# A change to a kernel

A Trainium2 kernel in Tile for eight cores. Each change is traced through the code before it is run; then its result is given, and at the end why.

## The inputs

From the reference program:

~~~python
kernel_name = 'mk_conv_preact_d1_conv_nchw256_d2cb5a'
_drawn_inputs = setup_float32
def setup_float32(seed: int = 0):
    np.random.seed(seed)
    _w = jnp.asarray
    def _rec_inputs():
        import jax
        import jax.numpy as jnp
        _gk = jax.random.key(0)
        x = -0.0003957 + 1 * jax.random.normal(jax.random.fold_in(_gk, 1), (16, 256, 56, 56), jnp.float32)
        return x
    x = _rec_inputs()
    def _L0_conv_setup():
        import jax, jax.numpy as jnp
        import numpy as np
        DIM, K, B, H, W = (256, 7, 16, 56, 56)
        EPS = 1e-05
        def _conv(x, w, pad, groups=1):
            return jax.lax.conv_general_dilated(x, w, window_strides=(1, 1), padding=[(pad, pad), (pad, pad)], dimension_numbers=('NCHW', 'OIHW', 'NCHW'), feature_group_count=groups)
        def _bn(x, g, b, m, v):
            scale = g / jnp.sqrt(v + EPS)
            bias = b - m * scale
            return x * scale[None, :, None, None] + bias[None, :, None, None]
        def _silu(x):
            return x * jax.nn.sigmoid(x)
        key = jax.random.key(0)
        ks = jax.random.split(key, 12)
        f = lambda k_, shp, s=0.05: jax.random.normal(k_, shp, jnp.float32) * s
        d = {'x': jax.random.normal(ks[0], (B, DIM, H, W), jnp.float32), 'w3': f(ks[1], (DIM, DIM, 3, 3)), 'g1': 1.0 + f(ks[2], (DIM,)), 'b1': f(ks[3], (DIM,)), 'm1': f(ks[4], (DIM,)), 'v1': jax.random.uniform(ks[4], (DIM,), jnp.float32) + 0.5, 'w1': f(ks[5], (DIM, DIM, 1, 1)), 'g2': 1.0 + f(ks[6], (DIM,)), 'b2': f(ks[7], (DIM,)), 'm2': f(ks[8], (DIM,)), 'v2': jax.random.uniform(ks[8], (DIM,), jnp.float32) + 0.5, 'dw7': f(ks[9], (DIM, 1, 7, 7)), 'dwk': f(ks[10], (DIM, 1, K, K)), 'g3': 1.0 + f(ks[11], (DIM,)), 'b3': f(ks[11], (DIM,)), 'm3': f(ks[11], (DIM,)), 'v3': jax.random.uniform(ks[11], (DIM,), jnp.float32) + 0.5}
        return d
    _L0_conv_all = _L0_conv_setup()
    _L0_conv_in = {k: v for k, v in _L0_conv_all.items() if k in ('w3', 'g1', 'b1', 'm1', 'v1', 'w1', 'g2', 'b2', 'm2', 'v2', 'dw7', 'dwk', 'g3', 'b3', 'm3', 'v3', )}
    del _L0_conv_all
    return {
        "x": x,
        "L0_conv_w3": _L0_conv_in["w3"],
        "L0_conv_g1": _L0_conv_in["g1"],
        "L0_conv_b1": _L0_conv_in["b1"],
        "L0_conv_m1": _L0_conv_in["m1"],
        "L0_conv_v1": _L0_conv_in["v1"],
        "L0_conv_w1": _L0_conv_in["w1"],
        "L0_conv_g2": _L0_conv_in["g2"],
        "L0_conv_b2": _L0_conv_in["b2"],
        "L0_conv_m2": _L0_conv_in["m2"],
        "L0_conv_v2": _L0_conv_in["v2"],
        "L0_conv_dw7": _L0_conv_in["dw7"],
        "L0_conv_dwk": _L0_conv_in["dwk"],
        "L0_conv_g3": _L0_conv_in["g3"],
        "L0_conv_b3": _L0_conv_in["b3"],
        "L0_conv_m3": _L0_conv_in["m3"],
        "L0_conv_v3": _L0_conv_in["v3"],
    }
def setup_float32(seed=0):
    import zlib
    import numpy as np
    out = dict(_drawn_inputs(seed))
    spreads = {}
    factors = {'L0_conv_b1': 3.752,
     'L0_conv_m1': 3.216,
     'L0_conv_g2': 3.666,
     'L0_conv_b2': 3.26,
     'L0_conv_m2': 3.269,
     'L0_conv_b3': 3.17,
     'L0_conv_m3': 3.018}
    for name, (base, spread) in spreads.items():
        noise = np.random.default_rng([zlib.crc32(name.encode()), seed]).standard_normal(out[name].shape)
        drawn = base * np.exp(spread * noise) if base else spread * noise
        out[name] = jnp.asarray(drawn.astype(out[name].dtype))
    for name, factor in factors.items():
        out[name] = (out[name] * factor).astype(out[name].dtype)
    return out
def setup_inputs():
    return {k: jnp.asarray(v).astype(jnp.bfloat16) for k, v in setup_float32(0).items()}
~~~

## The kernel

This version passes the check below.

~~~python
import concourse.tile as tile
from concourse import mybir, bass
from concourse.libnrt import PhysicalAddress
from concourse.masks import make_identity
from concourse.replica_groups import get_dma_mask_from_physical, logical_to_physical_core_id
BF = mybir.dt.bfloat16
F32 = mybir.dt.float32
HF = mybir.dt.float16
ET = mybir.EngineType
AF = mybir.ActivationFunctionType
ALU = mybir.AluOpType
HW = 3136
W = 56
PW = 62
NB = 7
BW = NB * W
CHUNKS = [(0, 2), (2, 2), (4, 2), (6, 1)]
PAR = ["g1", "b1", "m1", "v1", "g2", "b2", "m2", "v2", "g3", "b3", "m3", "v3"]
GI = [[3, -2, -2, 1, 1, 0], [0, -2, 2, 2, -2, 0], [0, -2, -2, 4, 4, 12]]
def input_shard_spec():
    return {"x": (("core_a", "core_b", "hbm"), None, None, None)}
def arm_route(arm):
    rank = arm.logical % 8
    lead = (arm.logical - rank) % 128
    pd = logical_to_physical_core_id(lead, arm.node_id_4, trn_type="TRN2")
    return rank, PhysicalAddress.from_phys(pd), get_dma_mask_from_physical(arm.pa.phys, pd)
def kernel(tc, ins, outs):
    nc = tc.nc
    out = outs[0]
    x = ins["x"]
    p_ = {k[len("L0_conv_"):]: v for k, v in ins.items() if k.startswith("L0_conv_")}
    outv = out.rearrange("n c h w -> n c (h w)")
    xv = x.rearrange("n (b p) h w -> p n b (h w)", p=128)
    units = [(i, b) for i in range(2) for b in range(2)]
    NC = len(CHUNKS)
    NP = len(units) * NC
    gat = [nc.dram_tensor(f"gat{k}", [8, 128, CHUNKS[k % NC][1] * 8 * W], BF, kind="Internal") for k in range(NP)]
    Z = nc.dram_tensor("ztab", [256, 147], BF, kind="Internal")
    with tc.sbuf_pool(name="const", bufs=1) as cp, \
            tc.sbuf_pool(name="stacks", bufs=2) as sp, \
            tc.sbuf_pool(name="small", bufs=4) as wp, \
            tc.sbuf_pool(name="evp", bufs=8) as ep, \
            tc.sbuf_pool(name="dnp", bufs=1) as dnp, \
            tc.psum_pool(name="psd", bufs=2) as psd, \
            tc.psum_pool(name="psw", bufs=2) as psw:
        xt = {u: cp.tile([128, HW], BF, name=f"xt{u[0]}{u[1]}") for u in units}
        xn = cp.tile([128, 14, NB, PW], BF, name="xn")
        Vb = [cp.tile([128, 6, 58, 14], HF, name=f"V{b}") for b in range(3)]
        V = {(0, 0): Vb[0], (0, 1): Vb[1], (1, 0): Vb[2], (1, 1): Vb[0]}
        wU = cp.tile([128, 2, 2, 3, 6, 128], HF, name="wU")
        wD = cp.tile([112, 32, 8, 56], BF, name="wD")
        dpl = [cp.tile([128, 6, 28, 14], HF, name=f"dpl{h}") for h in range(2)]
        d4 = cp.tile([128, 3, 392], HF, name="d4")
        tt = cp.tile([128, 6, 392], HF, name="tt")
        rcv = {c: cp.tile([128, 7, CHUNKS[c][1] * 8 * W], BF, name=f"rcv{c}") for c in (3,)}
        par = cp.tile([128, 12, 2], BF, name="par")
        setup = tc.sbuf_pool(name="setup", bufs=1)
        su = setup.__enter__()
        idn = su.tile([128, 3, 6, 128], HF, name="idn")
        first = tc.sbuf_pool(name="first", bufs=1)
        su0 = first.__enter__()
        kn = su0.tile([128, 2, 2, 49], BF, name="kn")
        kz = su0.tile([128, 2, 147], BF, name="kz")
        ident = su0.tile([128, 128], BF, name="ident")
        w3r = [p.tile([128, 2304], BF, name=f"w3r{m}") for m, p in enumerate((su0, su))]
        w1r = [p.tile([128, 256], BF, name=f"w1r{m}") for m, p in enumerate((su0, su))]
        half = HW // 2
        def load_params(eng, qs):
            for n in range(3):
                for q in qs:
                    eng.dma_start(out=par[:, 4 * n + q, :], in_=p_[PAR[4 * n + q]].rearrange("(b p) -> p b", p=128))
        order = tc.manual_schedule(engines={ET.SP, ET.PE, ET.DVE, ET.Activation, ET.Pool})
        order.__enter__()
        for n, k in enumerate(("dw7", "dwk")):
            nc.sync.dma_start(out=kn[:, n], in_=p_[k].rearrange("(b p) o kh kw -> p b (o kh kw)", p=128))
        nc.scalar.dma_start(out=xt[0, 0][:, 0:half], in_=xv[:, 0, 0, 0:half])
        nc.scalar.dma_start(out=xt[0, 0][:, half:HW], in_=xv[:, 0, 0, half:HW])
        load_params(nc.sync, (3,))
        nc.sync.dma_start(out=w3r[0][:], in_=p_["w3"][0:128].rearrange("o i kh kw -> o (i kh kw)"))
        nc.sync.dma_start(out=w1r[0][:], in_=p_["w1"][0:128].rearrange("o i kh kw -> o (i kh kw)"))
        make_identity(nc, ident[:])
        load_params(nc.gpsimd, (0,))
        G = cp.tile([128, 128], F32, name="G")
        nc.gpsimd.memset(G[:], 0.125)
        g3d = G[:].rearrange("p (a c) -> p a c", c=8)
        nc.gpsimd.affine_select(out=g3d, in_=g3d, compare_op=ALU.is_ge, fill=0.0, base=0,
                                pattern=[[-8, 16], [0, 8]], channel_multiplier=1)
        nc.gpsimd.affine_select(out=g3d, in_=g3d, compare_op=ALU.is_ge, fill=0.0, base=7,
                                pattern=[[8, 16], [0, 8]], channel_multiplier=-1)
        mh = cp.tile([128, 8], F32, name="mh")
        nc.gpsimd.memset(mh[:], -0.5)
        nc.gpsimd.memset(xn[:, :, :, 0:3], 0.0)
        nc.gpsimd.memset(xn[:, :, :, 59:62], 0.0)
        nc.gpsimd.memset(xn[:, 0:3, 0, :], 0.0)
        nc.gpsimd.memset(xn[:, 11:14, 6, :], 0.0)
        nc.vector.memset(kz[:], 0.0)
        nc.vector.memset(wD[:, 0:16].bitcast(F32), 0.0)
        warm = wp.tile([128, 1], F32, name="warm")
        nc.scalar.activation(out=warm[:], in_=ident[:, 0:1], func=AF.Silu)
        for kw_ in range(3):
            for v in range(6):
                nc.scalar.mul(out=idn[:, kw_, v, :], in_=ident[:], mul=float(GI[kw_][v]))
        def late_setup():
            for h in range(2):
                nc.gpsimd.memset(dpl[h][:, 0, :, 0:1], 0.0)
                nc.gpsimd.memset(dpl[h][:, 5, :, 13:14], 0.0)
            for b in range(3):
                nc.gpsimd.memset(Vb[b][:, :, 0:1, :], 0.0)
                nc.gpsimd.memset(Vb[b][:, :, 57:58, :], 0.0)
        def later_setup():
            load_params(nc.gpsimd, (1, 2))
            nc.gpsimd.memset(wD[:, 16:32].bitcast(F32), 0.0)
        def stats_a(i, b, between=None, lo=0, hi=7, st=None):
            if st is None:
                st = wp.tile([128, 7, 6], F32, name="st")
            for c in range(lo, hi):
                nc.vector.bn_stats(out=st[:, c, :], in_=xt[i, b][:, c * 448:(c + 1) * 448])
                if between:
                    between.get(c, lambda: None)()
            if hi < 7:
                return st
            mv = wp.tile([128, 2], F32, name="mv")
            nc.vector.bn_aggr(out=mv[:], in_=st[:])
            nc.vector.scalar_tensor_tensor(out=mv[:, 1:2], in0=mv[:, 0:1], scalar=mv[:, 0:1], in1=mv[:, 1:2],
                                           op0=ALU.mult, op1=ALU.add)
            return mv
        def stats_b(mv, fill=None, fill2=None):
            ps = psw.tile([128, BW], F32, name="psw")
            nc.tensor.matmul(ps[:, 0:2], lhsT=G[:], rhs=mv[:], start=True, stop=True)
            if fill:
                fill()
            gm = wp.tile([128, 2], F32, name="gm")
            nc.vector.tensor_copy(out=gm[:], in_=ps[:, 0:2])
            vg = wp.tile([128, 1], F32, name="vg")
            nc.vector.tensor_mul(out=vg[:], in0=gm[:, 0:1], in1=gm[:, 0:1])
            nc.vector.tensor_scalar(out=vg[:], in0=vg[:], scalar1=gm[:, 1:2], scalar2=-1.0, op0=ALU.subtract, op1=ALU.mult)
            nc.vector.tensor_scalar(out=vg[:], in0=vg[:], scalar1=0.0, scalar2=1e-5, op0=ALU.max, op1=ALU.add)
            rstd = wp.tile([128, 1], F32, name="rstd")
            nc.gpsimd.tensor_tensor(out=rstd[:], in0=vg[:], in1=mh[:, 0:1], op=ALU.pow)
            if fill2:
                fill2()
            nb = wp.tile([128, 1], F32, name="nb")
            nc.vector.tensor_scalar(out=nb[:], in0=gm[:, 0:1], scalar1=rstd[:], scalar2=-1.0, op0=ALU.mult, op1=ALU.mult)
            return rstd[:], nb[:]
        def normalise(i, b, eng=nc.gpsimd):
            rstd, nb = nrm[i, b]
            x3 = xt[i, b][:].rearrange("p (k r w) -> p r k w", k=NB, r=8)
            for o_, i_ in ((xn[:, 3:11, :, 3:59], x3),
                           (xn[:, 0:3, 1:7, 3:59], x3[:, 5:8, 0:6, :]),
                           (xn[:, 11:14, 0:6, 3:59], x3[:, 0:3, 1:7, :])):
                eng.tensor_scalar(out=o_, in0=i_, scalar1=rstd, scalar2=nb, op0=ALU.mult, op1=ALU.add)
        def stack(i, b):
            t = sp.tile([112, 16, NB, PW], BF, name="stk")
            for g in range(16):
                nc.sync.dma_start(out=t[:, g].rearrange("p k w -> p (k w)"),
                                  in_=xn[8 * g:8 * g + 8].rearrange("p r k w -> p (r k w)"))
            stk[i, b] = t
        def dw_table():
            nc.vector.tensor_add(out=kz[:, :, 49:98], in0=kn[:, 0], in1=kn[:, 1])
            nc.sync.dma_start(out=Z[:, :].rearrange("(b p) f -> p b f", p=128), in_=kz[:])
        def dw_weights(b):
            z = Z[:, :]
            for c in range(8):
                src = bass.AP(z.tensor, (128 * b + c) * 147, [[7, 14], [8 * 147, 16], [1, 56]])
                nc.sync.dma_start(out=wD[14 * c:14 * c + 14, 16 * b:16 * b + 16, c, :], in_=src)
        ve = cp.tile([128, 3, 2], F32, name="ve")
        rs = cp.tile([128, 3, 2], F32, name="rs")
        sc = cp.tile([128, 3, 2], F32, name="sc")
        bi = cp.tile([128, 3, 2], F32, name="bi")
        b12 = cp.tile([128, 2], F32, name="b12")
        p4 = par[:].rearrange("p (n q) b -> p n q b", q=4)
        def bn_a():
            nc.vector.tensor_scalar(out=ve[:], in0=p4[:, :, 3, :], scalar1=1e-5, scalar2=None, op0=ALU.add)
            nc.gpsimd.tensor_tensor(out=rs[:], in0=ve[:], in1=mh[:, 0:6].rearrange("p (a b) -> p a b", b=2), op=ALU.pow)
        def bn_s():
            nc.vector.tensor_mul(out=sc[:], in0=rs[:], in1=p4[:, :, 0, :])
        def bn_b():
            nc.vector.tensor_mul(out=bi[:], in0=sc[:], in1=p4[:, :, 2, :])
            nc.vector.tensor_sub(out=bi[:], in0=p4[:, :, 1, :], in1=bi[:])
            nc.vector.tensor_add(out=b12[:], in0=bi[:, 0, :], in1=bi[:, 1, :])
        t1 = [p.tile([128, 256], F32, name=f"t1{m}") for m, p in enumerate((su0, su))]
        def dense_scale(m):
            hv = w3r[m][:].bitcast(HF)
            if m == 0:
                nc.scalar.mul(out=t1[m][:], in_=w1r[m][:], mul=sc[:, 1, m:m + 1])
                nc.scalar.mul(out=hv, in_=w3r[m][:], mul=sc[:, 0, m:m + 1])
            else:
                nc.vector.tensor_scalar(out=t1[m][:], in0=w1r[m][:], scalar1=sc[:, 1, m:m + 1], scalar2=None, op0=ALU.mult)
                nc.vector.tensor_scalar(out=hv, in0=w3r[m][:], scalar1=sc[:, 0, m:m + 1], scalar2=None, op0=ALU.mult)
        def dense_join(m):
            c3 = w3r[m][:].bitcast(HF).rearrange("p (i t) -> p i t", t=9)[:, :, 4]
            nc.vector.tensor_add(out=c3, in0=c3, in1=t1[m][:])
        def dense_weights(m, n):
            kb, kh = divmod(n, 3)
            s3 = w3r[m][:].bitcast(HF).rearrange("p (i t) -> p i t", t=9)
            ps = psd.tile([128, 3, 512], F32, name="psd")
            for kw_ in range(3):
                lt = s3[:, kb * 128:(kb + 1) * 128, kh * 3 + kw_]
                for h in range(2):
                    lo = 1 if (h == 0 and kw_ > 0) else 0
                    hi = 2 if (h == 1 and kw_ == 1) else 3
                    nc.tensor.matmul(ps[:, h, lo * 128:hi * 128], lhsT=lt, rhs=idn[:, kw_, h * 3 + lo:h * 3 + hi, :],
                                     start=kw_ == 0, stop=kw_ == 2)
            nc.scalar.mul(out=wU[:, m, kb, kh, :, :].rearrange("p (h v) o -> p h (v o)", h=2), in_=ps[:, 0:2, 0:384], mul=1.0 / 12.0)
        def planes(i, b, h, slot, parts=range(3), pool=True):
            rstd, nb = nrm[i, b]
            d = dpl[slot]
            x4 = xt[i, b][:, h * half:(h + 1) * half].rearrange("p (h t q) -> p h t q", h=28, q=4)
            io = [(d[:, 1:5].rearrange("p k h t -> p k (h t)"), x4.rearrange("p h t q -> p q (h t)")),
                  (d[:, 0, :, 1:14], x4[:, :, 0:13, 3]),
                  (d[:, 5, :, 0:13], x4[:, :, 1:14, 0])]
            for k in parts:
                if pool:
                    nc.gpsimd.tensor_scalar(out=io[k][0], in0=io[k][1], scalar1=rstd, scalar2=nb, op0=ALU.mult, op1=ALU.add)
                else:
                    nc.scalar.activation(out=io[k][0], in_=io[k][1], func=AF.Identity, bias=nb, scale=rstd)
        def transform(i, b, h, slot, part=None):
            D = dpl[slot][:].rearrange("p k h t -> p k (h t)")
            o = V[i, b][:, :, 1 + 28 * h:29 + 28 * h, :].rearrange("p v h t -> p v (h t)")
            sub, add, ts = nc.vector.tensor_sub, nc.vector.tensor_add, nc.vector.tensor_scalar
            if part == 1:
                return transform_out(o)
            ts(out=d4[:], in0=D[:, 0:3], scalar1=4.0, scalar2=None, op0=ALU.mult)
            sub(out=tt[:, 0:2], in0=D[:, 3:5], in1=d4[:, 1:3])
            sub(out=tt[:, 2:4], in0=D[:, 3:5], in1=D[:, 1:3])
            sub(out=tt[:, 4], in0=d4[:, 0], in1=d4[:, 2])
            ts(out=tt[:, 2], in0=tt[:, 2], scalar1=2.0, scalar2=None, op0=ALU.mult)
            sub(out=tt[:, 5], in0=D[:, 5], in1=D[:, 3])
            if part is None:
                transform_out(o)
        def transform_out(o):
            sub, add = nc.vector.tensor_sub, nc.vector.tensor_add
            add(out=o[:, 1:4:2], in0=tt[:, 1:4:2], in1=tt[:, 0:3:2])
            sub(out=o[:, 2:5:2], in0=tt[:, 1:4:2], in1=tt[:, 0:3:2])
            add(out=o[:, 0], in0=tt[:, 4], in1=tt[:, 3])
            nc.vector.scalar_tensor_tensor(out=o[:, 5], in0=tt[:, 2], scalar=-2.0, in1=tt[:, 5], op0=ALU.mult, op1=ALU.add)
        def dw_step(b, stk, Dn, j):
            ps = psw.tile([128, BW], F32, name="psw")
            for d in range(7):
                for h in range(2):
                    g = 2 * j + h
                    lt = wD[:, 16 * b + g].rearrange("p c (o k) -> p k (c o)", k=7)[:, d]
                    nc.tensor.matmul(ps[64 * h:64 * h + 64, :], lhsT=lt, rhs=stk[:, g, :, d:d + W],
                                     start=d == 0, stop=d == 6, tile_position=(0, 64 * h))
            ev = ep.tile([128, BW], BF, name="ev")
            nc.scalar.copy(out=ev[:], in_=ps[:])
            nc.sync.dma_start(out=Dn[16 * j:16 * j + 16].rearrange("p o f -> p (o f)"), in_=ev[:])
        nrm, stk, Dn = {}, {}, {}
        ch = {}
        dw_table()
        nc.sync.dma_start(out=xt[0, 1][:], in_=xv[:, 0, 1, :])
        dw_weights(0)
        mv = stats_a(0, 0, {4: bn_a, 6: bn_s})
        dense_scale(0)
        nrm[0, 0] = stats_b(mv)
        dense_join(0)
        normalise(0, 0, nc.vector)
        late_setup()
        stack(0, 0)
        nc.sync.dma_start(out=w3r[1][:], in_=p_["w3"][128:256].rearrange("o i kh kw -> o (i kh kw)"))
        nc.sync.dma_start(out=w1r[1][:], in_=p_["w1"][128:256].rearrange("o i kh kw -> o (i kh kw)"))
        for b in range(2):
            nc.sync.dma_start(out=xt[1, b][:], in_=xv[:, 1, b, :])
        dense_weights(0, 0)
        dense_weights(0, 2)
        dense_weights(0, 3)
        planes(0, 0, 0, 0, [0], False)
        dense_weights(0, 5)
        planes(0, 0, 0, 0, [1, 2], False)
        mv = stats_a(0, 1)
        mvs = {}
        def stats1(b, part=None):
            if part != 1:
                mvs[b] = stats_a(1, b, hi=7 if part is None else 4)
            else:
                mvs[b] = stats_a(1, b, lo=4, st=mvs[b])
        def stats2(b):
            nrm[1, b] = stats_b(mvs[b])
        def dw_phase(u, slots):
            i, b = units[u]
            Dn[u] = dnp.tile([128, 8, BW], BF, name="Dn")
            for j in range(8):
                dw_step(b, stk[i, b], Dn[u], j)
                for f in slots.get(j, ()):
                    f()
        def stats01():
            nrm[0, 1] = stats_b(mv)
        def scale1():
            dense_scale(1)
            dense_join(1)
        dw_phase(0, {
            0: [stats01, lambda: transform(0, 0, 0, 0), lambda: dense_weights(0, 1), lambda: planes(0, 1, 0, 1)],
            1: [lambda: dense_weights(0, 4), lambda: transform(0, 1, 0, 1), scale1, lambda: normalise(0, 1)],
            2: [lambda: planes(0, 0, 1, 0, [0], False), lambda: planes(0, 1, 1, 1)],
            3: [lambda: planes(0, 0, 1, 0, [1, 2], False), lambda: transform(0, 0, 1, 0), later_setup],
            4: [lambda: transform(0, 1, 1, 1), bn_b],
        })
        first.__exit__(None, None, None)
        late = tc.sbuf_pool(name="late", bufs=2, reuse_waits="tile")
        lp = late.__enter__()
        reps = tc.sbuf_pool(name="reps", bufs=3, reuse_waits="tile")
        rp = reps.__enter__()
        stack(0, 1)
        dw_weights(1)
        groups = [list(range(8))]
        def d_mm(u, c):
            i, b = units[u]
            b0, nb_ = CHUNKS[c]
            R, N = nb_ * 8, nb_ * 8 * 14
            ps = psd.tile([128, 3, 512], F32, name="psd")
            for v in range(6):
                for n in range(6):
                    kb, kh = divmod(n, 3)
                    nc.tensor.matmul(ps[:, v // 2, (v % 2) * N:(v % 2) * N + N], lhsT=wU[:, b, kb, kh, v, :],
                                     rhs=V[i, kb][:, v, b0 * 8 + kh:b0 * 8 + kh + R, :], start=n == 0, stop=n == 5)
            ch[u, c] = ps
        def d_ev(u, c):
            N = CHUNKS[c][1] * 8 * 14
            ps = ch[u, c]
            mt = lp.tile([128, 6, 224], HF, name="m")
            m = mt[:].rearrange("p v f -> p (v f)")[:, 0:6 * N].rearrange("p (v f) -> p v f", v=6)
            nc.scalar.copy(out=m.rearrange("p (h v) f -> p h (v f)", v=2), in_=ps[:, :, 0:2 * N])
            ch[u, c] = m
        def d_a(u, c):
            N = CHUNKS[c][1] * 8 * 14
            m = ch[u, c]
            sd = lp.tile([128, 4, 224], HF, name="sd")[:, :, 0:N]
            m13, m24 = m[:, 1:5:2, :], m[:, 2:5:2, :]
            nc.vector.tensor_add(out=sd[:, 0:2], in0=m13, in1=m24)
            nc.vector.tensor_sub(out=sd[:, 2:4], in0=m13, in1=m24)
            hs = lp.tile([128, 3, 224], HF, name="hs")[:, :, 0:N]
            nc.vector.tensor_scalar(out=hs[:, 0], in0=sd[:, 1], scalar1=0.5, scalar2=None, op0=ALU.mult)
            nc.vector.tensor_scalar(out=hs[:, 1], in0=sd[:, 3], scalar1=4.0, scalar2=None, op0=ALU.mult)
            nc.vector.tensor_scalar(out=hs[:, 2], in0=sd[:, 1], scalar1=2.0, scalar2=None, op0=ALU.mult)
            y4 = lp.tile([128, 4, 224], HF, name="y4")[:, :, 0:N]
            t2 = lp.tile([128, 2, 224], HF, name="t2")[:, :, 0:N]
            nc.vector.tensor_add(out=t2, in0=m[:, 0:6:5, :], in1=sd[:, 0:3:2, :])
            nc.vector.tensor_add(out=y4[:, 0:4:3, :], in0=t2, in1=hs[:, 0:2])
            nc.vector.tensor_add(out=y4[:, 1], in0=sd[:, 2], in1=sd[:, 3])
            nc.vector.tensor_add(out=y4[:, 2], in0=sd[:, 0], in1=hs[:, 2])
            ch[u, c] = y4
        def d_s1(u, c):
            b = units[u][1]
            b0, nb_ = CHUNKS[c]
            rep = rp.tile([128, 896], BF, name="rep")[:, 0:nb_ * 448]
            nc.scalar.activation(out=rep.rearrange("p (f q) -> p q f", q=4), in_=ch[u, c], func=AF.Silu,
                                 bias=b12[:, b:b + 1], scale=1.0)
            ch[u, c] = rep
        def d_s2(u, c):
            b = units[u][1]
            nc.scalar.activation(out=ch[u, c], in_=ch[u, c], func=AF.Silu, bias=bi[:, 2, b:b + 1], scale=sc[:, 2, b:b + 1])
        def d_x(u, c):
            xc = xt[units[u]][:, chunk_cols(c)]
            eng = nc.vector if u == NU - 1 else nc.gpsimd
            eng.tensor_add(out=xc, in0=xc, in1=ch[u, c])
            send(u, c)
        def chunk_cols(c):
            b0, nb_ = CHUNKS[c]
            return slice(b0 * 448, (b0 + nb_) * 448)
        NU = len(units)
        def land(u, c):
            return rcv[c] if u == NU - 1 and c in rcv else gat[u * NC + c]
        coll = {}
        def open_exchange():
            coll["land"] = [land(u, c)[:] for u in range(NU) for c in range(NC)]
            coll["cm"] = tc.collective(replica_groups=groups, shared_outs=coll["land"], sems=NP + 1)
            coll["cc"] = coll["cm"].__enter__()
        def send(u, c):
            k, cc, dst = u * NC + c, coll["cc"], land(u, c)
            src = xt[units[u]][:, chunk_cols(c)]
            for arm in tc.SwitchCoreId([ET.Pool], n=256):
                rank, tpa, mask = arm_route(arm)
                if rank == 0:
                    if k == 0:
                        cc.wait_entry_barrier(synchronizes=coll["land"])
                else:
                    to = dst[:, rank - 1, :] if dst is rcv.get(c) else dst[rank]
                    cc.remote_dma(to, src, remote_sem=cc.sems[k], local_sem=cc.sems[NP],
                                  pid=tpa.pnc, routing_id=tpa.rid, dma_engine_mask=mask)
                    cc.wait_inc(cc.sems[NP], bin(mask).count("1"), acquire_for_writing=[src],
                                block_collective=k == NP - 1)
        def store(u, c):
            i, b = units[u]
            bsl, cs, k = slice(b * 128, (b + 1) * 128), chunk_cols(c), u * NC + c
            cc, dst = coll["cc"], land(u, c)
            ov = outv[2 + i:16:2, bsl, cs]
            for arm in tc.SwitchCoreId([ET.SP, ET.Pool], n=256):
                if arm.logical % 8 == 0:
                    cc.wait_inc(cc.sems[k], 3 * 16 + 4 * 8, acquire=[dst[:]])
                    nc.sync.dma_start(out=outv[i, bsl, cs], in_=xt[i, b][:, cs])
                    if dst is rcv.get(c):
                        nc.sync.dma_start(out=ov.rearrange("n c f -> c n f"), in_=dst[:])
                    else:
                        nc.sync.dma_start(out=ov, in_=dst[1:8])
            if k == NP - 1:
                coll["cm"].__exit__(None, None, None)
        def d_t(u, c):
            b0, nb_ = CHUNKS[c]
            dv = Dn[u][:].rearrange("p o (k w) -> p o k w", w=W)[:, ::-1, b0:b0 + nb_, :].rearrange("p o k w -> p k o w")
            r4 = ch[u, c].rearrange("p (k o w) -> p k o w", k=nb_, o=8)
            nc.vector.tensor_add(out=r4, in0=r4, in1=dv)
        def dense_phase(u, fill={}, first=None):
            for c in range(NC):
                d_mm(u, c)
                d_ev(u, c)
                if c == 0 and first:
                    first()
                if c < NC - 1:
                    if c > 0:
                        d_s1(u, c - 1)
                    if c > 1:
                        d_s2(u, c - 2)
                        d_x(u, c - 2)
                    d_a(u, c)
                    if c > 0:
                        d_t(u, c - 1)
                for f in fill.get(c, ()):
                    f()
        def tail(u):
            def t0():
                d_s1(u, 2)
                d_a(u, 3)
                d_t(u, 2)
            def t1():
                d_s2(u, 1)
                d_x(u, 1)
            def t2():
                d_s2(u, 2)
                d_x(u, 2)
            def t3():
                d_s1(u, 3)
                d_t(u, 3)
            def t4():
                d_s2(u, 3)
                d_x(u, 3)
            return [t0, t1, t2, t3, t4]
        def st(u, c):
            return lambda: store(u, c)
        def wu1():
            for n in range(6):
                dense_weights(1, n)
        open_exchange()
        dense_phase(0, {1: [lambda: stats1(0, 0)], 2: [lambda: stats1(0, 1)]}, wu1)
        t = tail(0)
        dw_phase(1, {
            0: [t[0], lambda: stats2(0)],
            1: [t[1], st(0, 0), lambda: planes(1, 0, 0, 0)],
            2: [t[2], lambda: stats1(1)],
            3: [t[3], lambda: normalise(1, 0)],
            4: [t[4], st(0, 1), lambda: transform(1, 0, 0, 0), lambda: planes(1, 0, 1, 1)],
            7: [st(0, 2)],
        })
        stack(1, 0)
        dense_phase(1, {0: [st(0, 3), lambda: stats2(1), lambda: transform(1, 0, 1, 1, 0), lambda: planes(1, 1, 0, 0)],
                        1: [lambda: transform(1, 0, 1, 1, 1), lambda: planes(1, 1, 1, 1)]})
        t = tail(1)
        dw_phase(2, {
            0: [t[0]],
            1: [t[1], st(1, 0), lambda: transform(1, 1, 0, 0)],
            2: [t[2]],
            3: [t[3], lambda: normalise(1, 1)],
            4: [t[4], st(1, 1), lambda: transform(1, 1, 1, 1)],
            7: [st(1, 2)],
        })
        stack(1, 1)
        dense_phase(2, {0: [st(1, 3)]})
        t = tail(2)
        dw_phase(3, {0: [t[0]], 1: [t[1], st(2, 0)], 2: [t[2]], 3: [t[3]], 4: [t[4], st(2, 1)], 6: [st(2, 2)], 7: [st(2, 3)]})
        dense_phase(3)
        for f in tail(3):
            f()
        for c in range(NC):
            store(3, c)
        reps.__exit__(None, None, None)
        late.__exit__(None, None, None)
        setup.__exit__(None, None, None)
        order.__exit__(None, None, None)
~~~

## The check

Each version is built for the chip and then run in the instruction-level simulator with its race detector on. The run must end, and the outputs must be finite and agree with the reference within bounds. A version can fail by a data race, a semaphore race, a deadlock, NaN or inf, wrong values, a read of memory that it has not written, or a refusal by the build. The simulator fills memory that was never written with NaN and refuses most reads of bytes that still belong to an earlier tile. Tile gives a tile its slot at its first write; tiles of one tag take their slots in the order in which the code first writes them, while other ready work may be reordered; a deadlock over slots is found when the kernel is built. The race detector takes semaphore waits and drains, with what follows from them, as order. Queue order serves between TensorE's matmuls and transposes, except in the row-tile case below; on another engine it does not order a compute instruction's write after an earlier compute instruction's read, whatever the distance. It also counts as data races, when nothing orders them, two engines on one PSUM bank and 32-partition quadrant, reads included; two matmuls from different row tiles of one tiling mode into one bank and quadrant; and two Pool instructions in which different Q7 cores both read or both write the same 16 partitions, the cores being counted from each operand's start partition. A wait on an engine's compute instruction covers its earlier compute instructions. Most reads of SBUF or PSUM bytes last written under another tensor's name are refused, padding included.

## Change 1, to the kernel above

~~~diff
--- before.py
+++ after.py
@@ -37,10 +37,12 @@
     gat = [nc.dram_tensor(f"gat{k}", [8, 128, CHUNKS[k % NC][1] * 8 * W], BF, kind="Internal") for k in range(NP)]
     Z = nc.dram_tensor("ztab", [256, 147], BF, kind="Internal")
     with tc.sbuf_pool(name="const", bufs=1) as cp, \
-            tc.sbuf_pool(name="stacks", bufs=2) as sp, \
+            tc.sbuf_pool(name="stacks", bufs=1) as sp, \
             tc.sbuf_pool(name="small", bufs=4) as wp, \
             tc.sbuf_pool(name="evp", bufs=8) as ep, \
             tc.sbuf_pool(name="dnp", bufs=1) as dnp, \
+            tc.sbuf_pool(name="late", bufs=2) as lp, \
+            tc.sbuf_pool(name="reps", bufs=3) as rp, \
             tc.psum_pool(name="psd", bufs=2) as psd, \
             tc.psum_pool(name="psw", bufs=2) as psw:
         xt = {u: cp.tile([128, HW], BF, name=f"xt{u[0]}{u[1]}") for u in units}
@@ -52,7 +54,6 @@
         dpl = [cp.tile([128, 6, 28, 14], HF, name=f"dpl{h}") for h in range(2)]
         d4 = cp.tile([128, 3, 392], HF, name="d4")
         tt = cp.tile([128, 6, 392], HF, name="tt")
-        rcv = {c: cp.tile([128, 7, CHUNKS[c][1] * 8 * W], BF, name=f"rcv{c}") for c in (3,)}
         par = cp.tile([128, 12, 2], BF, name="par")
         setup = tc.sbuf_pool(name="setup", bufs=1)
         su = setup.__enter__()
@@ -124,13 +125,13 @@
             nc.vector.scalar_tensor_tensor(out=mv[:, 1:2], in0=mv[:, 0:1], scalar=mv[:, 0:1], in1=mv[:, 1:2],
                                            op0=ALU.mult, op1=ALU.add)
             return mv
-        def stats_b(mv, fill=None, fill2=None):
-            ps = psw.tile([128, BW], F32, name="psw")
-            nc.tensor.matmul(ps[:, 0:2], lhsT=G[:], rhs=mv[:], start=True, stop=True)
+        def stats_b(mv, fill=None, fill2=None, wide=False):
+            ps = (psd.tile([128, 3, 512], F32, name="psd")[:, 0] if wide else psw.tile([128, BW], F32, name="psw"))[:, 0:2]
+            nc.tensor.matmul(ps, lhsT=G[:], rhs=mv[:], start=True, stop=True)
             if fill:
                 fill()
             gm = wp.tile([128, 2], F32, name="gm")
-            nc.vector.tensor_copy(out=gm[:], in_=ps[:, 0:2])
+            nc.vector.tensor_copy(out=gm[:], in_=ps)
             vg = wp.tile([128, 1], F32, name="vg")
             nc.vector.tensor_mul(out=vg[:], in0=gm[:, 0:1], in1=gm[:, 0:1])
             nc.vector.tensor_scalar(out=vg[:], in0=vg[:], scalar1=gm[:, 1:2], scalar2=-1.0, op0=ALU.subtract, op1=ALU.mult)
@@ -149,9 +150,11 @@
                            (xn[:, 0:3, 1:7, 3:59], x3[:, 5:8, 0:6, :]),
                            (xn[:, 11:14, 0:6, 3:59], x3[:, 0:3, 1:7, :])):
                 eng.tensor_scalar(out=o_, in0=i_, scalar1=rstd, scalar2=nb, op0=ALU.mult, op1=ALU.add)
-        def stack(i, b):
+        def stack(i, b, mid=None):
             t = sp.tile([112, 16, NB, PW], BF, name="stk")
             for g in range(16):
+                if g == 8 and mid:
+                    mid()
                 nc.sync.dma_start(out=t[:, g].rearrange("p k w -> p (k w)"),
                                   in_=xn[8 * g:8 * g + 8].rearrange("p r k w -> p (r k w)"))
             stk[i, b] = t
@@ -275,7 +278,7 @@
             else:
                 mvs[b] = stats_a(1, b, lo=4, st=mvs[b])
         def stats2(b):
-            nrm[1, b] = stats_b(mvs[b])
+            nrm[1, b] = stats_b(mvs[b], wide=b == 0)
         def dw_phase(u, slots):
             i, b = units[u]
             Dn[u] = dnp.tile([128, 8, BW], BF, name="Dn")
@@ -284,7 +287,7 @@
                 for f in slots.get(j, ()):
                     f()
         def stats01():
-            nrm[0, 1] = stats_b(mv)
+            nrm[0, 1] = stats_b(mv, wide=True)
         def scale1():
             dense_scale(1)
             dense_join(1)
@@ -296,10 +299,6 @@
             4: [lambda: transform(0, 1, 1, 1), bn_b],
         })
         first.__exit__(None, None, None)
-        late = tc.sbuf_pool(name="late", bufs=2, reuse_waits="tile")
-        lp = late.__enter__()
-        reps = tc.sbuf_pool(name="reps", bufs=3, reuse_waits="tile")
-        rp = reps.__enter__()
         stack(0, 1)
         dw_weights(1)
         groups = [list(range(8))]
@@ -358,27 +357,33 @@
             b0, nb_ = CHUNKS[c]
             return slice(b0 * 448, (b0 + nb_) * 448)
         NU = len(units)
+        rcv = {}
         def land(u, c):
-            return rcv[c] if u == NU - 1 and c in rcv else gat[u * NC + c]
+            return rcv[c] if c in rcv else gat[u * NC + c]
         coll = {}
-        def open_exchange():
-            coll["land"] = [land(u, c)[:] for u in range(NU) for c in range(NC)]
-            coll["cm"] = tc.collective(replica_groups=groups, shared_outs=coll["land"], sems=NP + 1)
-            coll["cc"] = coll["cm"].__enter__()
+        def landing(u):
+            return [land(u, c)[:] for c in range(NC)]
         def send(u, c):
-            k, cc, dst = u * NC + c, coll["cc"], land(u, c)
-            src = xt[units[u]][:, chunk_cols(c)]
+            k, src = u * NC + c, xt[units[u]][:, chunk_cols(c)]
+            if c == 0:
+                coll["cm"] = tc.collective(replica_groups=groups, shared_outs=landing(u), sems=NC + 1,
+                                           alternate_barrier_sems=True)
+                coll["cc"] = coll["cm"].__enter__()
+            cc, dst = coll["cc"], land(u, c)
+            coll[k] = cc.sems[c]
             for arm in tc.SwitchCoreId([ET.Pool], n=256):
                 rank, tpa, mask = arm_route(arm)
                 if rank == 0:
-                    if k == 0:
-                        cc.wait_entry_barrier(synchronizes=coll["land"])
+                    if c == 0:
+                        cc.wait_entry_barrier(synchronizes=landing(u))
                 else:
-                    to = dst[:, rank - 1, :] if dst is rcv.get(c) else dst[rank]
-                    cc.remote_dma(to, src, remote_sem=cc.sems[k], local_sem=cc.sems[NP],
+                    to = dst[:, rank - 1, :] if c in rcv else dst[rank]
+                    cc.remote_dma(to, src, remote_sem=cc.sems[c], local_sem=cc.sems[NC],
                                   pid=tpa.pnc, routing_id=tpa.rid, dma_engine_mask=mask)
-                    cc.wait_inc(cc.sems[NP], bin(mask).count("1"), acquire_for_writing=[src],
-                                block_collective=k == NP - 1)
+                    cc.wait_inc(cc.sems[NC], bin(mask).count("1"), acquire_for_writing=[src],
+                                block_collective=c == NC - 1)
+            if c == NC - 1 and u < NU - 1:
+                coll["cm"].__exit__(None, None, None)
         def store(u, c):
             i, b = units[u]
             bsl, cs, k = slice(b * 128, (b + 1) * 128), chunk_cols(c), u * NC + c
@@ -386,12 +391,12 @@
             ov = outv[2 + i:16:2, bsl, cs]
             for arm in tc.SwitchCoreId([ET.SP, ET.Pool], n=256):
                 if arm.logical % 8 == 0:
-                    cc.wait_inc(cc.sems[k], 3 * 16 + 4 * 8, acquire=[dst[:]])
-                    nc.sync.dma_start(out=outv[i, bsl, cs], in_=xt[i, b][:, cs])
-                    if dst is rcv.get(c):
+                    cc.wait_inc(coll[k], 3 * 16 + 4 * 8, acquire=[dst[:]])
+                    if c in rcv:
                         nc.sync.dma_start(out=ov.rearrange("n c f -> c n f"), in_=dst[:])
                     else:
                         nc.sync.dma_start(out=ov, in_=dst[1:8])
+                    nc.sync.dma_start(out=outv[i, bsl, cs], in_=xt[i, b][:, cs])
             if k == NP - 1:
                 coll["cm"].__exit__(None, None, None)
         def d_t(u, c):
@@ -439,19 +444,22 @@
         def wu1():
             for n in range(6):
                 dense_weights(1, n)
-        open_exchange()
+            setup.__exit__(None, None, None)
+            rcvp = landp.__enter__()
+            rcv.update({c: rcvp.tile([128, 7, CHUNKS[c][1] * 8 * W], BF, name=f"rcv{c}") for c in (0, 1, 3)})
+        landp = tc.sbuf_pool(name="landp", bufs=1, reuse_waits="tile")
         dense_phase(0, {1: [lambda: stats1(0, 0)], 2: [lambda: stats1(0, 1)]}, wu1)
         t = tail(0)
         dw_phase(1, {
-            0: [t[0], lambda: stats2(0)],
-            1: [t[1], st(0, 0), lambda: planes(1, 0, 0, 0)],
-            2: [t[2], lambda: stats1(1)],
-            3: [t[3], lambda: normalise(1, 0)],
-            4: [t[4], st(0, 1), lambda: transform(1, 0, 0, 0), lambda: planes(1, 0, 1, 1)],
-            7: [st(0, 2)],
+            0: [t[0]],
+            1: [t[1], st(0, 0)],
+            2: [t[2], lambda: stats2(0), lambda: planes(1, 0, 0, 0)],
+            3: [t[3], lambda: stats1(1)],
+            4: [t[4], lambda: normalise(1, 0), lambda: transform(1, 0, 0, 0), lambda: planes(1, 0, 1, 1)],
+            7: [st(0, 1)],
         })
-        stack(1, 0)
-        dense_phase(1, {0: [st(0, 3), lambda: stats2(1), lambda: transform(1, 0, 1, 1, 0), lambda: planes(1, 1, 0, 0)],
+        stack(1, 0, st(0, 3))
+        dense_phase(1, {0: [st(0, 2), lambda: stats2(1), lambda: transform(1, 0, 1, 1, 0), lambda: planes(1, 1, 0, 0)],
                         1: [lambda: transform(1, 0, 1, 1, 1), lambda: planes(1, 1, 1, 1)]})
         t = tail(1)
         dw_phase(2, {
@@ -459,19 +467,17 @@
             1: [t[1], st(1, 0), lambda: transform(1, 1, 0, 0)],
             2: [t[2]],
             3: [t[3], lambda: normalise(1, 1)],
-            4: [t[4], st(1, 1), lambda: transform(1, 1, 1, 1)],
-            7: [st(1, 2)],
+            4: [t[4], lambda: transform(1, 1, 1, 1)],
+            7: [st(1, 1)],
         })
-        stack(1, 1)
-        dense_phase(2, {0: [st(1, 3)]})
+        stack(1, 1, st(1, 3))
+        dense_phase(2, {0: [st(1, 2)]})
         t = tail(2)
-        dw_phase(3, {0: [t[0]], 1: [t[1], st(2, 0)], 2: [t[2]], 3: [t[3]], 4: [t[4], st(2, 1)], 6: [st(2, 2)], 7: [st(2, 3)]})
+        dw_phase(3, {0: [t[0]], 1: [t[1], st(2, 0)], 2: [t[2]], 3: [t[3]], 4: [t[4]], 5: [st(2, 1)], 7: [st(2, 3), st(2, 2)]})
         dense_phase(3)
         for f in tail(3):
             f()
         for c in range(NC):
             store(3, c)
-        reps.__exit__(None, None, None)
-        late.__exit__(None, None, None)
-        setup.__exit__(None, None, None)
+        landp.__exit__(None, None, None)
         order.__exit__(None, None, None)
~~~

### Trace

1. Hunks in order.
 - `stk` goes from 2 slots to 1. `late` (lp) and `reps` (rp) become pools open from the start.
 - `rcv3` leaves `const`.
 - `stats_b` gains `wide`, which puts its matmul in a `psd` tile instead of `psw`.
 - `stack` gains `mid`, called at g == 8.
 - `stats2(0)` and `stats01` become wide.
 - `land` returns `rcv[c]` for every unit where c is in `rcv`. `send` opens one collective per unit with NC + 1 = 5 semaphores, and closes it at c == 3 for units 0 to 2. `store` waits on `coll[k]` and writes its own slice last.
 - `wu1` closes `setup`, opens `landp` and makes rcv0, rcv1, rcv3.
 - Slots of the phases move. The closing pool exits become `landp`'s.

2. Space, per partition, padded to 32 bytes. Const without rcv: xt 25088, xn 12160, V 3 × 9760 = 29280, wU 18432, wD 28672, dpl 9408, d4 2368, tt 4704, par 64, G 512, mh 32, ve/rs/sc/bi/b12 160. The sum is 130880. Then stk 13888 gives 144768; small 4 × (192 + 6 × 32) = 1536 gives 146304; ev 8 × 800 = 6400 gives 152704; Dn 6272 gives 158976; late 2 × (2688 + 1792 + 1344 + 1792 + 896) = 17024 gives 176000; reps 5376 gives 181376.
 With setup (4608 + 4608 + 512 + 1024 = 10752) and first (416 + 608 + 256 + 4608 + 512 + 1024 = 7424) the peak is 199552. With landp (12544 + 12544 + 6272 = 31360) it is 212736.
 The Trainium skill's SBUF page leaves about 208 KiB after the descriptor scratch. That is about 100 bytes spare. The version before summed to 130880 + 6272 + 27776 + 1536 + 6400 + 6272 + 10752 + 22400 = 212288 and built. The growth is 448 bytes. It fits, barring an unseen small allocation.

3. Pool nesting. `first` closes after `dw_phase(0)`, so `setup` is the innermost open pool when `wu1` closes it. `landp` is only constructed before `dense_phase(0)`, and is entered after that exit. Are setup tiles used later? `idn`, `w3r[1]`, `w1r[1]` and `t1[1]` are read by `scale1` (phase 0, slot 1) and by `dense_weights`, whose last call is in `wu1`. Nothing reads them afterwards.

4. Bytes of rcv. They lie over setup tiles that PE reads in `wu1`. Could a peer write them early? The first remote write is in `send(0, 0)`, from `d_x(0, 0)` at c == 2 of `dense_phase(0)`. `send` opens the collective with `shared_outs=landing(u)` first, and `landing(0)` names the rcv tiles. That opening takes the slot and waits for the old readers. `rcv.update` ran at c == 0, so `land` already finds them.

5. Reuse of rcv between units. Unit 1's arrivals overwrite what `store(0, c)` reads. The stores of unit 0 come at phase 1 slot 1 (c = 0), slot 7 (c = 1), inside `stack(1, 0)` (c = 3), and at c == 0 of `dense_phase(1)` (c = 2). `send(1, 0)` comes at c == 2 of `dense_phase(1)`, after all four. Unit 1: slot 1, slot 7, `stack(1, 1)`, `dense_phase(2)` c == 0, then `send(2, 0)` at c == 2. Unit 2: slots 1, 5, 7, 7 of phase 3, then `send(3, 0)` in `dense_phase(3)`. The opening with `shared_outs=landing(u)` therefore has every earlier read traced before it. Chunk 2 lands in `gat[u*4+2]`, which is separate per unit.

6. Semaphores. `coll[k] = cc.sems[c]` is set at send and used by `store`. `store` takes `cc = coll["cc"]`; the next opening is `send(u+1, 0)`, so this is still unit u's object. Each `sems[c]` receives one unit's increments, the same 3 × 16 + 4 × 8 = 80 as before.
 Can unit 1's increments meet unit 0's wait if the numbers are recycled? A peer sends only after the lead has opened the collective, which follows the reads in step 5, and each read follows its own `wait_inc`. So the waits are ordered before the new increments.

7. Waits after the close. `send(0, 3)` at slot 4 runs `coll["cm"].__exit__`, while `st(0, 1)`, `st(0, 3)` and `st(0, 2)` call `cc.wait_inc` later. Does the exit clear or refuse them? The body of the collective is not printed. What is printed is that the local wait at c == 3 carries `block_collective` and that no new collective opens before the stores. `alternate_barrier_sems=True` separates adjacent barriers. No failure can be drawn from these lines, but the point stays the largest unknown.

8. One stk slot. `stack(0, 1)` follows all of `dw_phase(0)`, whose matmuls are the last readers of the old stack. The same holds for `stack(1, 0)` after phase 1 and `stack(1, 1)` after phase 2. Its first write waits for PE, and PE waits for nothing later on SP: `ev` has 8 slots for 8 steps, and `Dn`'s DMAs wait for `d_t(u, 3)` on DVE at slot 3, which no SP instruction behind them feeds. No slot cycle follows.

9. `mid` inside `stack`. With g 0 to 7 issued, SP reaches `store(0, 3)` and the lead waits for peers' `send(0, 3)`, issued at slot 4 of their phase 1. Those sends need the unit 0 barrier only, passed long before. The eight DMAs before it need `normalise(1, 0)`, on Pool at slot 4, ahead of the Pool share of this store. The wait can end. All 16 groups are written before PE's first read of the later phase.

10. Wide statistics. A `psd` tile has three 2 KiB banks, two slots make six, and `psw` takes two, eight in all. `[:, 0]` then `[:, 0:2]` gives [128, 2] inside one bank. The matmul has `start=True`, so it overwrites, and `gm` copies just those two columns. For `stats2(0)` at slot 2 of phase 1, the four `d_ev` of unit 0 have already drained the earlier psd tiles. In `stats01` the psd tiles before it are drained by ACT in `dense_weights`. Reuse of the slot orders DVE's read before the next matmul there.

11. Moved work. `planes(1, 0, 0, 0)` follows `stats2(0)` in slot 2, so `nrm[1, 0]` exists. `transform(1, 0, 0, 0)` is at slot 4 and writes Vb[2], which unit 0 and 1's matmuls do not read. `normalise(1, 0)` writes xn after `stack(0, 1)` was issued, with a tracked wait on those DMAs. `small` tags see four `mv`, four `rstd` and four `nb` in four slots, so no retained statistic is overwritten. `stats1(1)` at slot 3 reads xt[1, 1] before its `d_x`.

12. Store order. The lead's own xt slice now goes out after the peers' data. xt is not written again after `d_x` for that chunk, so the values are the same. For c 0 and 1 the source is rcv [128, 7, 896] against `ov` as c n f, matching shapes, and `rank - 1` runs 0 to 6.

13. End. `store(3, 3)` has k = 15 and closes the last collective, then `landp` closes, then `order`. The with-block closes lp and rp.

14. Nothing traced fails. The riskiest new access is a peer's write into rcv[c] for unit u + 1 over unit u's data; the opening of the next collective with `shared_outs=landing(u + 1)`, placed after every `store(u, c)`, closes it. What remains is the margin of about 100 bytes and the waits after the collective's exit, whose code is left out. The forecast is a pass, with a semaphore fault the main alternative.

Verdict before the run: it passes the check (chance of passing: 66 in 100).

### Result

The version deadlocked.

~~~text
concourse.bass_interp.DeadlockException: Deadlock detected!
Tile Dn_1345 (needed by I-1363, InstDMACopy from kernel.py::250) is waiting for a slot of tag 'Dn' (without tag= or offset=, a tile's tag is its name) of pool 'dnp' (bufs=1); all of that tag's slots are held by Dn_327.
Tile psw_2983 (needed by I-2984, InstMatmult from kernel.py::246) is waiting for a slot of tag 'psw' (without tag= or offset=, a tile's tag is its name) of pool 'psw' (bufs=2); all of that tag's slots are held by psw_2947, psw_2965.
If the tiles on a line above must be live at the same time, raise bufs= for their tag or give some of them another tag.
Core 0, ins I-1397, InstDMACopy from kernel.py::250 deadlocked waiting for instruction I-1363, InstDMACopy from kernel.py::250 to start in instruction I-1397
Core 0, ins I-1849, BassTileSwitchBlock from kernel.py::392 deadlocked waiting for instruction I-1397, InstDMACopy from kernel.py::250 to start in instruction I-1849
Core 0, ins I-1963, InstDMACopy from kernel.py::250 deadlocked waiting for instruction I-1849, BassTileSwitchBlock from kernel.py::392 to start in instruction I-1963
Core 0, ins I-1965, InstTensorTensor from kernel.py::354 deadlocked waiting for instruction I-1849, BassTileSwitchBlock from kernel.py::392 to start in instruction I-1965
Core 0, ins I-1966, BassTileSwitchBlock from kernel.py::374 deadlocked waiting for instruction I-1965, InstTensorTensor from kernel.py::354 to complete in instruction I-1966
Core 0, ins I-1966, BassTileSwitchBlock from kernel.py::374 deadlocked waiting for instruction I-1904, InstRemoteWaitInc from kernel.py::394 to start in instruction I-1966
Core 0, ins I-1966, BassTileSwitchBlock from kernel.py::374 deadlocked waiting for instruction I-1931, InstRemoteWaitInc from kernel.py::394 to start in instruction I-1966
Core 0, ins I-1966, BassTileSwitchBlock from concourse/kerne
~~~

## Trying a fix

The first Dn line names phase 1: I-1363, the `Dn` DMA of j = 0, needs the slot of Dn_327, which only `d_t(0, 3)` at slot 3 frees. Behind it on SP wait I-1397 (j = 1) and then I-1849, the SP and Pool switch of `store(0, 0)` at slot 1. Pool cannot pass that switch, as I-1965, the add of `d_x(0, 2)`, shows. The change moved `stats2(0)` behind it to slot 2, so its `rstd` is stuck on Pool; DVE stops at `nb`, ahead of `d_t(0, 3)`. That closes the cycle. The `psw` line follows: ACT stops at `d_s2(0, 3)`. The last line is cut. A repair must put the `rstd` ahead of the switch; moving only `stats2(0)` keeps the other slots. Later phases have no such Pool result before `d_t(u, 3)`.

~~~diff
--- before.py
+++ after.py
@@ -453,6 +453,6 @@
         dw_phase(1, {
             0: [t[0]],
-            1: [t[1], st(0, 0)],
-            2: [t[2], lambda: stats2(0), lambda: planes(1, 0, 0, 0)],
+            1: [t[1], lambda: stats2(0), st(0, 0)],
+            2: [t[2], lambda: planes(1, 0, 0, 0)],
             3: [t[3], lambda: stats1(1)],
             4: [t[4], lambda: normalise(1, 0), lambda: transform(1, 0, 0, 0), lambda: planes(1, 0, 1, 1)],
~~~

Pool now computes `rstd` before the switch of `store(0, 0)`, so DVE reaches `d_t(0, 3)`, Dn_327 is freed and SP drains to the switch. The wide matmul still finds a `psd` slot, since every `d_ev` of unit 0 precedes it, and no tile is added. What the deadlock may have hidden is a fault in the waits announced after a collective closed. Those waits carry most of the doubt. Chance of passing: 77 in 100.

The patched version passed the check.

The run confirms that `stats2(0)` ahead of `st(0, 0)` ends the deadlock, and that the late waits and the space pass; the patched version was not run on a chip. The patch cures the fault and gives up only the placement of `stats2(0)` at slot 2. "A repair must put the `rstd` ahead of the switch" is too strong: the block could instead move past `t[3]`, or stop naming Pool.

## Why change 1 failed

The rule, from the message, is that a switch block inside `tc.manual_schedule`, which here lists every engine, holds the order of each engine it names: it starts only after the earlier work of each has started, and the later work of each starts only after it. A wait on SP thus becomes a wait on Pool. Before the change, `stats2(0)` in slot 0 put its `pow` on Pool ahead of `store(0, 0)`, so DVE could reach `d_t(0, 3)`.

On a chip. The build stops while the instructions are being ordered, so no program exists and nothing reaches a chip.

On a chip. The build stops while the instructions are being ordered, so no program exists and nothing reaches a chip.

The trace in hindsight. Step 8 went wrong: "`Dn`'s DMAs wait for `d_t(u, 3)` on DVE at slot 3, which no SP instruction behind them feeds." It followed SP alone, and did not ask what the Pool half of `SwitchCoreId([ET.SP, ET.Pool], n=256)` holds back.

Step 11 named the move of `stats2(0)` but checked only that `nrm[1, 0]` exists and that `small` has slots enough, not the order on each engine. Reading slots 0 to 3 per engine would have shown the loop. The kernel before the change has the same block and the same single `Dn` slot, so the place of `stats2(0)` was the thing to test.

Step 9 is right that the lead waits at the store: a default `wait_inc` only declares a count, but SP waits at the store's first DMA, which reads `dst`. It errs in "Those sends need the unit 0 barrier only": on each peer's Pool, `send(0, 3)` also stands behind that core's own `store(0, 0)` block, and its data needs `d_t(0, 3)`.

Step 14's main alternative, a semaphore fault, was misplaced: the patched version keeps the waits after the close, and it passed.

To carry over. When work that one engine finishes for another is moved past a switch block naming several engines, follow each named engine's earlier instructions to the slot they wait for, and check that the slot's release does not need the moved work.
